# A change to a kernel

A Trainium2 kernel in raw Bass. Each change is traced through the code before it is run; then its result is given, and at the end why.

## The kernel

This version passes the check below. Parts that the changes do not touch are left out, as marked.

~~~python
import concourse.bass as bass
from concourse import mybir
from contextlib import ExitStack
F32 = mybir.dt.float32
BF16 = mybir.dt.bfloat16
I32 = mybir.dt.int32
ALU = mybir.AluOpType
ACT = mybir.ActivationFunctionType
AX = mybir.AxisListType
P = 128
B, S, D = 4, 512, 256
H, HD = 16, 16
TB = S // P
T = B * TB
KT = D // P
HG = 4
NG = H // HG
# ... lines 18 to 20 left out
LEAVES, HID, DEPTH = 16, 64, 4
NODES = LEAVES - 1
SETS = 3
SLOTS = T + LEAVES - 1
# ... lines 25 to 31 stand in the diff
PT_LAG, OUT_LAG = 3, 4
FIRST_Y = [42, 46]
# ... lines 34 to 46 left out
NU = len(MAX_UNITS)
assert NU == len(EXP_UNITS)
MAX_BANKS, EXP_BANKS = 2, 3
PV_LAG = 3
LOAD_LEAD = 3
WARM = {0: 10, 1: 6}
LEAD = 20
LN_STEPS = 14
ROUTE_STEPS = 9
# ... lines 56 to 62 stand in the diff
MINUS_AT = [13 - LEAD + 11 * n for n in range(1, 5)]
def build(nc, x, ctxt, g_x, g_f, wq, bq, wk, bk, wv, bv, wo, bo, trees, out):
    xr = x.rearrange("b (t p) d -> b p t d", p=P)
# ... lines 66 to 72 stand in the diff
        def sb(name, shape, dt=F32):
            return stack.enter_context(nc.sbuf_tensor(name, shape, dt))
        def pb(name, shape, dt=F32):
            return stack.enter_context(nc.psum_tensor(name, shape, dt))
        def sem(name):
            return stack.enter_context(nc.semaphore(name))
        X = sb("X", [P, T, D])
        XS = sb("XS", [P, T, D])
        XT = sb("XT", [P, KT, S])
# ... lines 82 to 91 left out
        VA = sb("VA", [P, 2, TB, VROW])
        PT = sb("PT", [P, 2, HG, SEEN])
        AT = sb("AT", [P, NG, S])
        OT = sb("OT", [P, 2, S])
        ident = sb("ident", [P, P])
        identb = sb("identb", [P, P], BF16)
# ... lines 98 to 100 left out
        trib = sb("trib", [P, P], BF16)
        onesb = sb("onesb", [P, P], BF16)
        ones32 = sb("ones32", [P, P])
# ... lines 104 to 109 stand in the diff
        rden = sb("rden", [P, TB * HG])
        nbb = sb("nbb", [P, SETS * NODES])
# ... lines 112 to 118 left out
        MX = sb("MX", [P, 2, NG, TB, HG])
# ... lines 120 to 123 left out
        POSI = sb("POSI", [P, T * SETS], I32)
        LEAFI = MX[:, :, :, :, :].rearrange("p n g t h -> p (n g t h)").bitcast(I32)[:, 0:NT]
        CX = [XS[:, TB * (B - 1):TB * B, :]] * (B - 1) + [Q32[:, 0:2, :].rearrange("p c (t d) -> p (c t) d", d=D)]
        pt0 = PT[:, 0, :, :].rearrange("p h s -> p (h s)")
        pt1 = PT[:, 1, :, :].rearrange("p h s -> p (h s)")
# ... lines 129 to 135 left out
        used = [0]
        def carve(region, cols, dt=F32):
            words = cols * (2 if dt == BF16 else 4) // 4
            used[0] += words
            part = region[:, used[0] - words:used[0]]
            return part if dt == F32 else part.bitcast(dt)
        vaf = VA[:, :, :, :].rearrange("p a t c -> p (a t c)")
        atf = AT[:, :, :].rearrange("p g s -> p (g s)")
        def va(n, t):
            return VA[:, n, t, 0:H * VW].rearrange("p (h c) -> p h c", c=VW)
        TS = T * SETS
        q32f = Q32[:, :, :].rearrange("p c s -> p (c s)")
# ... lines 148 to 177 stand in the diff
            return (YQ[t // (T // 2)][:, t % (T // 2), :], XS[:, t, :], YV[:, t, :])[s]
        YT = QK[:, 1, 1, :].bitcast(F32).rearrange("p (n s k c) -> p n s k c", n=2, s=2, k=KT)
# ... lines 180 to 185 left out
        ps_exp = pb("ps_exp", [P, EXP_BANKS, 512])
        ps_max = pb("ps_max", [P, MAX_BANKS, 512])
        ps_pv = pb("ps_pv", [P, 512])
        ps_a = pb("ps_a", [P, 512])
# ... lines 190 to 195 stand in the diff
        c_in = [sem(f"c_in{b}") for b in range(B)]
        w_in = [sem(f"w_in{n}") for n in range(4)]
        small_in = sem("small_in")
        bias_in = sem("bias_in")
        node_in = sem("node_in")
        consts = sem("consts")
        ones_in = sem("ones_in")
        bob_ready = sem("bob_ready")
# ... lines 204 to 208 left out
        xn_ready = sem("xn_ready")
# ... lines 210 to 213 left out
        first_out = [sem(f"first_out{n}") for n in range(2)]
        first_in = [sem(f"first_in{n}") for n in range(2)]
        qk_in = [sem(f"qk_in{n}") for n in range(2)]
        max_full, max_free = sem("max_full"), sem("max_free")
        mp_ready = sem("mp_ready")
        mt_in = [sem(f"mt_in{n}") for n in range(2)]
        exp_full, exp_free = sem("exp_full"), sem("exp_free")
        pv_done = sem("pv_done")
# ... lines 222 to 231 stand in the diff
        y_out = [sem(f"y_out{n}") for n in range(YSR)]
        u_in = [[sem(f"u_in{s}{b}") for b in range(B)] for s in range(SETS)]
        ta_full, ta_free, td_full, td_free = (sem(n) for n in ("ta_full", "ta_free", "td_full", "td_free"))
        s_full, s_max, s_exp, p_full, p_free, o_full, out_ready = (
            sem(n) for n in ("s_full", "s_max", "s_exp", "p_full", "p_free", "o_full", "out_ready"))
# ... lines 237 to 245 left out
        for b in range(B):
            ahead = b + 2 if b + 2 < B else None
# ... lines 248 to 280 left out
            return scratch[bank_of[what]]
# ... lines 282 to 296 stand in the diff
        block = stack.enter_context(nc.Block())
        @block.sync
        def _(sp):
            sp.dma_start(X[:, 0:TB, :], xr[0]).then_inc(x_in[0], 16)
            sp.dma_start(CX[0], cr[0]).then_inc(c_in[0], 16)
            for n, w in enumerate((wq, wk, wv, wo)):
                sp.dma_start(RAW[n], w.rearrange("(a p) d -> p a d", p=P)).then_inc(w_in[n], 16)
# ... lines 304 to 326 left out
            def bounce_in(b):
                if b >= 2:
                    sp.wait_ge(exp_full, NU * NG * (b - 1))
                for s, used in enumerate((Q_PARTS, K_PARTS)):
                    sp.wait_ge(parts_out[s], 32 * b)
# ... lines 332 to 334 left out
            def load_ctx(b):
                sp.wait_ge(a_full, turn["ct", b - 1, 0] + 1)
                sp.wait_ge(d_full, turn["ct", b - 1, 1] + 1)
                if b == B - 1:
# ... lines 339 to 350 stand in the diff
                if b + 3 < B:
# ... lines 352 to 357 stand in the diff
                        sp.dma_start(W1[:, LEAVES * 2 * HID * s:LEAVES * 2 * HID * (s + 1)].rearrange("p (l n) -> p l n", l=LEAVES),
                                     trees[s][2].rearrange("l (p j) h -> p l (j h)", j=2)).then_inc(w1_in, 16)
            for s in range(SETS):
                if s == 0:
                    sp.wait_ge(exp_full, NU * NG * B)
                if s == 2:
                    sp.wait_ge(pv_done, TB * NG * B)
                sp.dma_start(W2[s][0:HID, :].rearrange("p (l d) -> p l d", l=LEAVES),
                             trees[s][4].rearrange("l h d -> h l d")).then_inc(w2_in[s], 16)
# ... lines 367 to 383 stand in the diff
                    sp.wait_ge(y_free, r + 1)
                    sp.dma_start(ys_dram[r // PAIRS][rows(r), :].rearrange("(k p) d -> p k d", p=P),
                                 YS[:, r % YSR, 0:n, :]).then_inc(y_out[r % YSR], 16)
            for n in range(T):
                sp.wait_ge(out_ready, n + 1)
                sp.dma_start(outr[n // TB, :, n % TB, :], X[:, n, :]).then_inc(out_done, 16)
            sp.wait_ge(out_done, 16 * T)
        @block.gpsimd
        def _(pool):
            links = 0
            def link(ins):
                nonlocal links
                links += 1
                ins.then_inc(chain_pool, 1)
                pool.wait_ge(chain_pool, links)
# ... lines 399 to 437 left out
            def split(b):
                for c in (0, 2):
# ... lines 440 to 443 left out
                    nc.gpsimd.tensor_tensor(PARTS[:, c, 2, :], Q32[:, c, :], PARTS[:, c, 1, :],
                                            ALU.subtract).then_inc(parts_ready, 1)
# ... lines 446 to 451 stand in the diff
            pool.wait_ge(bob_ready, 1)
            for b in range(B):
                pool.wait_ge(xn_ready, XN1_TURN(b))
                xb = X[:, TB * b:TB * (b + 1), :]
# ... lines 456 to 473 stand in the diff
            def gather_y(s, t):
# ... lines 475 to 482 stand in the diff
                    pool.wait_ge(y_full, PAIRS * (s + 1) + 4 + t)
# ... lines 484 to 493 left out
        def _(act):
# ... lines 495 to 564 left out
            for b in range(B):
                for hg in range(NG):
# ... lines 567 to 569 left out
                    for u, (j, heads) in enumerate(EXP_UNITS):
# ... lines 571 to 579 left out
                        for m, at in enumerate(MINUS_AT):
                            if NG * b + m + 1 < NG * B:
                                if NU * hg + u == at + 1:
                                    evac_minus_max(NG * b + m + 1)
                                if NU * hg + u == at + 2:
                                    load_minus_max(NG * b + m + 1)
                        if b and NU * hg + u == AOT_AT + 1:
# ... lines 587 to 593 stand in the diff
                                evac_ct(b + 2)
# ... lines 595 to 602 left out
            evac(("x2t", B - 1, 0), XT[:, 0, :], ps_a[:, :])
            act.wait_ge(leaf_ready, 1)
            def evac_y(n):
# ... lines 606 to 618 stand in the diff
                r = i - 1
                if r >= 0:
                    leaf = [nc.scalar.value_load(LEAFI[0:1, j:j + 1], min_val=0, max_val=LEAVES - 1) for j in slots(r)]
                    act.wait_ge(h_full, r + 1)
                    if r >= 2:
                        act.wait_ge(y_full, r - 1)
                    for k, j in enumerate(slots(r)):
                        half = slice(HID * k, HID * (k + 1))
# ... lines 627 to 645 left out
        def _(pe):
            pe.wait_ge(consts, 2)
            def transposes(what, srcs, idn=ident, dt=F32):
                ps = claim(pe, what)
# ... lines 650 to 784 left out
            def node_scores_pe(b):
                ps = claim(pe, ("n", b, 0))
# ... lines 787 to 793 left out
                if b == B - 2:
                    for k in range(KT):
# ... lines 796 to 801 stand in the diff
            turn_x(0)
# ... lines 803 to 821 left out
            for b in range(B):
# ... lines 823 to 827 left out
                for n in range(NU * NG + (PV_LAG if b == B - 1 else 0)):
# ... lines 829 to 847 left out
                    for half in range(2):
                        if b and n == O_AT + half:
                            project_o(b - 1, [half])
                        if b + 2 < B:
# ... lines 852 to 857 left out
                            if n == K_AT + half:
                                project_k(b + 2, [half])
                    if b == 2 and n == X2T_LATE:
# ... lines 861 to 871 stand in the diff
            project_o(B - 1)
            hold(4)
# ... lines 874 to 895 stand in the diff
            def turn_y(n):
                b, s = divmod(n, 2)
                pe.wait_ge(u_in[s][b], 16 * TB)
                for k in range(KT):
                    if n:
                        pe.wait_ge((ta_free, td_free)[k], n)
                    for t in range(TB):
                        last = nc.tensor.transpose(ps_exp[:, k, P * t:P * (t + 1)],
                                                   y_rows(s, TB * b + t)[:, P * k:P * (k + 1)], ident[:, :])
# ... lines 905 to 935 stand in the diff
                if 0 <= r < NP:
                    for s in range(SETS):
                        if SLOTS * s in slots(r):
# ... lines 939 to 983 left out
        def _(dve):
            links = 0
            def link(ins):
                nonlocal links
                links += 1
                ins.then_inc(chain_dve, 1)
                dve.wait_ge(chain_dve, links)
# ... lines 991 to 1100 left out
            def normalise(b, hg):
# ... lines 1102 to 1107 left out
                nc.vector.tensor_tensor(
# ... lines 1109 to 1111 left out
                    ALU.mult).then_inc(d_free, 1)
            def evac_aot(b):
                evac(("aot", b, 1), copy(AOT[:, 1, :], ps_d[:, :]))
# ... lines 1115 to 1121 stand in the diff
                for u in halves:
                    ps, full, free = ((ps_a, a_full, a_free), (ps_d, d_full, d_free))[u]
                    pair = X[:, TB * b + 2 * u:TB * b + 2 * u + 2, :]
                    dve.wait_ge(full, turn["o", b, u] + 1)
                    nc.vector.scalar_tensor_tensor(
                        out=pair, in0=ps[:, :].rearrange("p (a s) -> p a s", a=KT), scalar=tg[:, 0:1], in1=pair,
                        op0=ALU.mult, op1=ALU.add).then_inc(free, 1)
# ... lines 1129 to 1147 left out
            def score_shift(b):
                lo, hi = TB * b, TB * (b + 1)
# ... lines 1150 to 1198 left out
            def route(first, last, step):
                lo, hi = SETS * first, SETS * last
                if step == 0:
                    dve.wait_ge(d_free, turn["n", last // TB - 1, 0] + 1)
                    if first == 0:
                        dve.wait_ge(parts_ready, parts_done(B - 1))
                    link(nc.vector.tensor_scalar(GO[:, lo:hi, :].rearrange("p n k -> p (n k)"),
                                                 SC[:, first:last, :].rearrange("p t n -> p (t n)"), 0.0, None, ALU.is_ge))
                elif step == 1:
                    link(nc.vector.tensor_copy(LV[0][:, lo:hi, 1], GO[:, lo:hi, 0]))
                elif step == 2:
                    link(nc.vector.tensor_scalar(LV[0][:, lo:hi, 0], GO[:, lo:hi, 0], -1.0, 1.0, ALU.mult, ALU.add))
                elif step < ROUTE_STEPS:
                    d, c = (step - 1) // 2, step % 2
                    child = LV[d][:, lo:hi, :].rearrange("p n (k c) -> p n k c", c=2)
                    if c:
                        link(nc.vector.tensor_tensor(child[:, :, :, 1], LV[d - 1][:, lo:hi, :],
                                                     GO[:, lo:hi, 2 ** d - 1:2 ** (d + 1) - 1], ALU.mult))
                    else:
                        link(nc.vector.tensor_tensor(child[:, :, :, 0], LV[d - 1][:, lo:hi, :], child[:, :, :, 1],
                                                     ALU.subtract))
                elif step < ROUTE_STEPS + last - first:
                    t = first + step - ROUTE_STEPS
                    if t == 0:
                        ins = nc.vector.tensor_copy(CUM[:, 0:w], sel[:, 0:w])
                    else:
                        ins = nc.vector.tensor_tensor(CUM[:, w * t:w * (t + 1)], CUM[:, w * (t - 1):w * t],
                                                      sel[:, w * t:w * (t + 1)], ALU.add)
                    if t == last - 1:
                        ins.then_inc(sel_ready, 1)
                        if last < T:
# ... lines 1230 to 1235 stand in the diff
                        maxima(NU * NG * b + k + LEAD)
# ... lines 1237 to 1266 left out
                    if b and k >= LN_AT[b]:
                        for step in range(LN_PER_UNIT):
                            second_norm(b - 1, LN_PER_UNIT * (k - LN_AT[b]) + step)
                    if b == 2 and k == X2T_LATE + 1:
# ... lines 1271 to 1283 stand in the diff
            for step in range(1, X2T_STEP):
# ... lines 1285 to 1294 left out
            def fin_row(r):
# ... lines 1296 to 1368 stand in the diff
                for n in range(2):
# ... lines 1370 to 1397 left out
def XN2_TURN(b):
    return [5, 6, 7, 8][b]
# ... lines 1400 to 1402 left out
def kernel(**inputs):
# ... lines 1404 to 1409 left out
    for name in _INS:
        a = _np.ascontiguousarray(inputs[name])
        arrays[f"in_{name}_dram"] = a
        args.append(nc.dram_tensor(f"in_{name}_dram", a.shape, _mybir.dt.from_np(a.dtype), kind="ExternalInput").ap())
# ... lines 1414 to 1418 left out
~~~

## The check

Each version is built for the chip and then run in the instruction-level simulator with its race detector on. The run must end, and the outputs must be finite and agree with the reference within bounds. A version can fail by a data race, a semaphore race, a deadlock, NaN or inf, wrong values, a read of memory that it has not written, or a refusal by the build. The simulator fills memory that was never written with NaN and refuses most reads of bytes that still belong to an earlier tile. The race detector takes semaphore waits and drains, with what follows from them, as order. Queue order serves between TensorE's matmuls and transposes, except in the row-tile case below; on another engine it does not order a compute instruction's write after an earlier compute instruction's read, whatever the distance. It also counts as data races, when nothing orders them, two engines on one PSUM bank and 32-partition quadrant, reads included; two matmuls from different row tiles of one tiling mode into one bank and quadrant; and two Pool instructions in which different Q7 cores both read or both write the same 16 partitions, the cores being counted from each operand's start partition. A wait on an engine's compute instruction covers its earlier compute instructions. Most reads of SBUF or PSUM bytes last written under another tensor's name are refused, padding included.

## Change 1, to the kernel above

~~~diff
--- before.py
+++ after.py
@@ -25,7 +25,9 @@
 NT = SETS * SLOTS
 PAIRS = (SLOTS + 1) // 2
 NP = SETS * PAIRS
-LOADS = T // 2
+EARLY = T - TB
+GXSR = 3
+ZERO_ROWS = SLOTS * P // 32
 GXR = 4
 YSR = 4
 PR_RING = 4
@@ -56,7 +58,8 @@
 NORM_AT = 16
 CT_AT, XT_AT, Q_AT, K_AT = 17, 19, 22, 24
 V_AT, AOT_AT, O_AT = 7, 11, 13
-LN_AT, X2T_AT, NODE_AT = [None, 27, 16, 16], 30, 34
+LN_AT, X2T_AT, NODE_AT = [None, 27, 16, 16], [None, None, 30, 28], [None, None, 34, 31]
+RANK_AT = 37
 X2T_LATE, NODE_LATE = 0, 2
 X2T_STEP = 5
 LN_PER_UNIT = 2
@@ -66,7 +69,7 @@
     cr = ctxt.rearrange("b (t p) d -> b p t d", p=P)
     outr = out.rearrange("b (t p) d -> b p t d", p=P)
     parts_dram = nc.dram_tensor("parts_dram", (B, 2, 3, D, S), BF16, kind="Internal").ap()
-    xs_dram = [nc.dram_tensor(f"xs_dram{s}", (B * S, D), F32, kind="Internal").ap() for s in range(SETS)]
+    xs_dram = [nc.dram_tensor(f"xs_dram{s}", (SLOTS * P, D), F32, kind="Internal").ap() for s in range(SETS)]
     ys_dram = [nc.dram_tensor(f"ys_dram{s}", (SLOTS * P, D), F32, kind="Internal").ap() for s in range(SETS)]
     stack = ExitStack()
     with stack:
@@ -104,6 +107,7 @@
         node_sum = sb("node_sum", [P, SETS * NODES])
         shift = sb("shift", [P, TB])
         iota_row = sb("iota_row", [P, P])
+        zeros = sb("zeros", [P, ZERO_ROWS * D // P])
         bias = sb("bias", [P, 2, KT])
         bvb = sb("bvb", [P, D])
         bob = sb("bob", [P, D])
@@ -148,30 +152,34 @@
         GO = carve(q32f, TS * NODES, BF16).rearrange("p (n k) -> p n k", k=NODES)
         LV = [carve(q32f, TS * 2 ** d, BF16).rearrange("p (n k) -> p n k", k=2 ** d) for d in (1, 2, 3, 4)]
         CUM = carve(q32f, TS * LEAVES, BF16)
+        RKA = carve(q32f, EARLY * SETS * LEAVES)
+        assert used[0] <= q32f.shape[1]
         used[0] = 0
-        ONE16 = carve(vaf, LEAVES)
-        TOT = carve(vaf, SETS * LEAVES)
-        CEND = carve(vaf, SETS * LEAVES)
-        BEG = carve(vaf, SETS * LEAVES)
-        POSF = carve(vaf, TS)
-        ENDS = carve(vaf, SETS * LEAVES)
-        LEAFOF = carve(vaf, TS)
-        LEAFF = carve(vaf, SETS * SLOTS)
-        assert used[0] <= vaf.shape[1] and SLOTS % 2
-        used[0] = 0
-        RK = carve(atf, TS * LEAVES)
+        RKB = carve(atf, TB * SETS * LEAVES)
+        OVER = carve(atf, TB * SETS * LEAVES)
+        LEQ = carve(atf, SETS * SLOTS * 2 * LEAVES, BF16)
+        LEAFF = carve(atf, SETS * SLOTS)
+        assert used[0] <= atf.shape[1] and SLOTS % 2
         used[0] = 0
         GX = Q32[:, :, :].rearrange("p c s -> p (c s)").rearrange("p (n k d) -> p n k d", n=GXR, k=2)
-        GXS = XT[:, :, :].rearrange("p k s -> p (k s)").rearrange("p (n k a c) -> p n k a c", n=2, k=2, a=2)
-        GXT = carve(pt1, T * D)
+        GXS = carve(pt1, GXSR * 2 * D).rearrange("p (n k a c) -> p n k a c", n=GXSR, k=2, a=2)
         W1S = carve(pt1, 2 * 2 * 2 * HID).rearrange("p (n k d) -> p n k d", n=2, k=2)
         HT = carve(pt1, 2 * 2 * P).rearrange("p (n k d) -> p n k d", n=2, k=2)
         assert used[0] <= pt1.shape[1]
         used[0] = 0
         partsf = PARTS[:, :, :, :].rearrange("p c n s -> p (c n s)").bitcast(F32)
-        LEQ = carve(partsf, SETS * SLOTS * LEAVES, BF16)
-        POSY = carve(partsf, TS, I32)
+        ONE16 = carve(partsf, LEAVES)
+        COUNT = carve(partsf, SETS * LEAVES, I32)
+        PAGES = carve(partsf, SETS * LEAVES)
+        MORE = carve(partsf, SETS * LEAVES)
+        FIRST = carve(partsf, SETS * LEAVES)
+        ROOM = carve(partsf, SETS * LEAVES)
+        BACK = carve(partsf, SETS * LEAVES)
+        STEP = carve(partsf, SETS * LEAVES)
+        ENDS = carve(partsf, SETS * 2 * LEAVES)
+        POSF = carve(partsf, TS)
         YS = carve(partsf, YSR * 2 * D).rearrange("p (n k d) -> p n k d", n=YSR, k=2)
+        assert used[0] <= partsf.shape[1]
         YQ = [region[:, 0:T // 2 * D].rearrange("p (t d) -> p t d", d=D) for region in (vaf, atf)]
         YV = QK[:, 1, 0, :].bitcast(F32).rearrange("p (t d) -> p t d", t=T)
         def y_rows(s, t):
@@ -190,6 +198,8 @@
         ps_d = pb("ps_d", [P, 512])
         def ps_y(i):
             return ps_a if i % 2 == 0 else ps_d
+        def ps_xt(u):
+            return ps_pv[:, :] if u % 2 == 0 else ps_exp[:, 2, :]
         def ps_prt(n):
             return ps_pv[:, :] if n % 2 == 0 else ps_exp[:, 2, :]
         x_in = [sem(f"x_in{b}") for b in range(B)]
@@ -222,10 +232,12 @@
         ot_ready = sem("ot_ready")
         out_done = sem("out_done")
         xs_out = [sem(f"xs_out{s}") for s in range(SETS)]
+        zero_ready = sem("zero_ready")
+        xs_zero = [sem(f"xs_zero{s}") for s in range(SETS)]
         w1_in = sem("w1_in")
         w2_in = [sem(f"w2_in{n}") for n in range(SETS)]
-        sel_ready, rank_full, pos_ready, leaf_ready, pos_y_ready = (
-            sem(n) for n in ("sel_ready", "rank_full", "pos_ready", "leaf_ready", "pos_y_ready"))
+        sel_ready, rank_full, pos_ready, leaf_ready = (
+            sem(n) for n in ("sel_ready", "rank_full", "pos_ready", "leaf_ready"))
         gx_in = [sem(f"gx_in{n}") for n in range(GXR)]
         xt_full, xt_free, h_full, w1_ready, ht_free, y_full, y_free = (
             sem(n) for n in ("xt_full", "xt_free", "h_full", "w1_ready", "ht_free", "y_full", "y_free"))
@@ -282,15 +294,6 @@
         def slots(p):
             first = SLOTS * (p // PAIRS) + 2 * (p % PAIRS)
             return [first] if p % PAIRS == PAIRS - 1 else [first, first + 1]
-        def turned_at(u):
-            s, n = divmod(u, LOADS)
-            return max(0, n - 1) if s == 0 else PAIRS * (s - 1) + LOADS + 5 + n
-        turns = {}
-        for u in range(SETS * LOADS):
-            turns.setdefault(turned_at(u), []).append(u)
-        loads = {}
-        for u in range(SETS * LOADS):
-            loads.setdefault(max(0, turned_at(u) - LOAD_LEAD), []).append(u)
         def rows(p):
             first = 2 * P * (p % PAIRS)
             return slice(first, first + P * len(slots(p)))
@@ -339,12 +342,19 @@
                     sp.wait_ge(parts_ready, parts_done(b - 1))
                     sp.wait_ge(parts_dve, parts_done(b - 1))
                 sp.dma_start(CX[b], cr[b]).then_inc(c_in[b], 16)
+            def fill_rows(s):
+                if s == 0:
+                    sp.wait_ge(zero_ready, 1)
+                each = ZERO_ROWS * D // P
+                sp.dma_start(xs_dram[s].rearrange("r d -> (r d)").rearrange("(p n e) -> p n e", p=P, e=each),
+                             zeros[:, :].unsqueeze(1).to_broadcast([P, SLOTS * P // ZERO_ROWS, each])).then_inc(xs_zero[s], 16)
             load_ctx(1)
             bounce_out(0)
             first_bounce_in()
             bounce_out(1)
             load_ctx(2)
             bounce_in(1)
+            fill_rows(0)
             for b in range(B):
                 if b + 2 < B:
                     bounce_out(b + 2)
@@ -352,6 +362,7 @@
                     load_ctx(b + 3)
                 if b + 2 < B:
                     bounce_in(b + 2)
+                    fill_rows(b + 1)
                 if b == B - 2:
                     sp.wait_ge(exp_full, NU * NG * (B - 1))
                     for s in range(SETS):
@@ -367,17 +378,22 @@
                 sp.dma_start(W2[s][HID + 1:P, :].rearrange("p (l d) -> p l d", l=LEAVES),
                              trees[s][4][:, 1:HID, :].rearrange("l h d -> h l d")).then_inc(w2_in[s], 16)
                 sp.dma_start(W2[s][HID:HID + 1, :], trees[s][5].rearrange("(a l) d -> a (l d)", a=1)).then_inc(w2_in[s], 16)
+            def load_rows(u):
+                k = len(slots(u))
+                if u == 0:
+                    sp.wait_ge(pos_ready, 3)
+                if u % PAIRS == 0:
+                    sp.wait_ge(xs_out[u // PAIRS], 16 * T)
+                if u >= GXR:
+                    sp.wait_ge(xt_full, u - GXR + 1)
+                sp.dma_start(GX[:, u % GXR, 0:k, :],
+                             xs_dram[u // PAIRS][rows(u), :].rearrange("(k p) d -> p k d", p=P)
+                             ).then_inc(gx_in[u % GXR], 16)
+            for u in range(LOAD_LEAD):
+                load_rows(u)
             for i in range(NP + GXR + 1):
-                for u in loads.get(i, []):
-                    s, n = divmod(u, LOADS)
-                    if u == 0:
-                        sp.wait_ge(pos_y_ready, 1)
-                    sp.wait_ge(xs_out[s], 16 * T)
-                    if u >= GXR:
-                        sp.wait_ge(xt_full, u - GXR + 1)
-                    sp.dma_start(GX[:, u % GXR, :, :],
-                                 xs_dram[s][2 * P * n:2 * P * (n + 1), :].rearrange("(k p) d -> p k d", p=P)
-                                 ).then_inc(gx_in[u % GXR], 16)
+                if i + LOAD_LEAD < NP:
+                    load_rows(i + LOAD_LEAD)
                 r = i - GXR - 1
                 if r >= 0:
                     n = len(slots(r))
@@ -446,6 +462,7 @@
                     pool.wait_ge(parts_ready, parts_done(b, c))
             split(0)
             split(1)
+            nc.gpsimd.memset(zeros[:, :], 0.0).then_inc(zero_ready, 1)
             pool.wait_ge(small_in, 16 * SMALLS)
             pool.wait_ge(tanh_done, 1)
             nc.gpsimd.tensor_scalar(bob[:, :], bob[:, :], tg[:, 0:1], None, ALU.mult).then_inc(bob_ready, 1)
@@ -456,18 +473,28 @@
                 nc.gpsimd.tensor_tensor(xb, xb, bob[:, :].unsqueeze(1).to_broadcast([P, TB, D]), ALU.add).then_inc(xb_ready, 1)
                 if b + 2 < B:
                     split(b + 2)
+            def scatter(s, t):
+                c = t * SETS + s
+                if t == 0:
+                    pool.wait_ge(xs_zero[s], 16)
+                nc.gpsimd.indirect_dma_start(
+                    out=xs_dram[s][:, :], out_offset=bass.IndirectOffsetOnAxis(ap=POSI[:, c:c + 1], axis=0),
+                    in_=XS[:, t, :], in_offset=None).then_inc(xs_out[s], 16)
+            pool.wait_ge(xn_ready, XN2_TURN(B - 2))
+            pool.wait_ge(pos_ready, 1)
+            for t in range(EARLY):
+                scatter(0, t)
             pool.wait_ge(xn_ready, XN2_TURN(B - 1))
-            for s in range(SETS):
-                pool.wait_ge(pos_ready, 1 if s == 0 else 2)
+            pool.wait_ge(pos_ready, 2)
+            for t in range(EARLY, T):
+                scatter(0, t)
+            pool.wait_ge(pos_ready, 3)
+            for s in range(1, SETS):
                 for t in range(T):
-                    c = t * SETS + s
-                    if s:
-                        ahead = t // 2 - 2 if s == 1 else 10 + 3 * t // 4
-                        if ahead > 0:
-                            pool.wait_ge(h_full, ahead)
-                    nc.gpsimd.indirect_dma_start(
-                        out=xs_dram[s][:, :], out_offset=bass.IndirectOffsetOnAxis(ap=POSI[:, c:c + 1], axis=0),
-                        in_=XS[:, t, :], in_offset=None).then_inc(xs_out[s], 16)
+                    ahead = t // 2 - 2 if s == 1 else 10 + 3 * t // 4
+                    if ahead > 0:
+                        pool.wait_ge(h_full, ahead)
+                    scatter(s, t)
             def stored(s):
                 for n in range(YSR):
                     pool.wait_ge(y_out[n], 16 * len(range(n, PAIRS * (s + 1), YSR)))
@@ -475,8 +502,8 @@
                 c = t * SETS + s
                 nc.gpsimd.indirect_dma_start(
                     out=y_rows(s, t), out_offset=None, in_=ys_dram[s][:, :],
-                    in_offset=bass.IndirectOffsetOnAxis(ap=POSY[:, c:c + 1], axis=0)).then_inc(u_in[s][t // TB], 16)
-            pool.wait_ge(pos_y_ready, 1)
+                    in_offset=bass.IndirectOffsetOnAxis(ap=POSI[:, c:c + 1], axis=0)).then_inc(u_in[s][t // TB], 16)
+            pool.wait_ge(leaf_ready, 1)
             for s in range(2):
                 stored(s)
                 for t in range(T if s == 0 else 2 * TB):
@@ -587,7 +614,7 @@
                             evac_aot(b - 1)
                         if b == 2 and NU * hg + u == X2T_LATE + 1:
                             evac(("x2t", 0, 0), XT[:, 0, :], ps_a[:, :])
-                        if b >= 2 and NU * hg + u == X2T_AT + 2:
+                        if b >= 2 and NU * hg + u == X2T_AT[b] + 2:
                             evac(("x2t", b - 1, 0), XT[:, 0, :], ps_a[:, :])
                         if b + 2 < B:
                             if NU * hg + u == CT_AT + 1:
@@ -606,13 +633,13 @@
                 act.wait_ge(ta_full, n + 1)
                 nc.scalar.activation(YT[:, n // 2 % 2, n % 2, 0, :], ps_exp[:, 0, :], ACT.Copy).then_inc(ta_free, 1)
             for i in range(NP + 1):
-                for u in turns.get(i, []):
-                    s, n = divmod(u, LOADS)
-                    act.wait_ge(xt_full, u + 1)
-                    if s:
-                        act.wait_ge(w1_ready, PAIRS * (s - 1) + LOADS + n + 1)
-                    nc.scalar.activation(GXT[:, D * (T - 2 - 2 * n):D * (T - 2 * n)], ps_exp[:, u % 2, :], ACT.Copy
-                                         ).then_inc(xt_free, 1)
+                if i < NP:
+                    k = len(slots(i))
+                    act.wait_ge(xt_full, i + 1)
+                    if i >= GXSR:
+                        act.wait_ge(h_full, i - GXSR + 1)
+                    nc.scalar.activation(GXS[:, i % GXSR, 0:k, :, :].rearrange("p k a c -> p (k a c)"),
+                                         ps_xt(i)[:, 0:k * D], ACT.Copy).then_inc(xt_free, 1)
                 for n in range(2):
                     if i == FIRST_Y[n] + 1:
                         evac_y(n)
@@ -796,6 +823,23 @@
                         last = nc.tensor.matmul(ps[:, w * TB:w * (TB + 1)], ones32[:, :], NODET[:, k, :],
                                                 start=(k == 0), stop=(k == KT - 1))
                 last.then_inc(d_full, 1)
+            w = SETS * LEAVES
+            sel = LV[3].rearrange("p n k -> p (n k)")
+            def ranks(ps, first, last):
+                nc.tensor.matmul(ps, trib[:, :], sel[:, w * first:w * last], start=True, stop=False,
+                                 skip_group_check=True)
+                lo = 0 if first else 1
+                nc.tensor.matmul(ps[:, w * lo:w * (last - first)], onesb[:, :],
+                                 CUM[:, w * (first + lo - 1):w * (last - 1)], start=False, stop=True,
+                                 skip_group_check=True)
+            def early_ranks():
+                pe.wait_ge(sel_ready, 1)
+                pe.wait_ge(max_free, NU * NG * B)
+                ranks(ps_max[:, 0, 0:T // 2 * w], 0, T // 2)
+                ranks(ps_max[:, 1, 0:(EARLY - T // 2) * w], T // 2, EARLY)
+                nc.tensor.matmul(ps_max[:, 1, (EARLY - T // 2) * w:(EARLY - T // 2 + 1) * w], onesb[:, :],
+                                 CUM[:, w * (EARLY - 1):w * EARLY], start=True, stop=True,
+                                 skip_group_check=True).then_inc(rank_full, 1)
             turn_ctx(0)
             turn_w(0)
             turn_w(1)
@@ -861,11 +905,14 @@
                         second_norm_pe(0)
                     if b == 2 and n == NODE_LATE:
                         node_scores_pe(0)
-                    if b >= 2 and n == X2T_AT:
+                    if b >= 2 and n == X2T_AT[b]:
                         second_norm_pe(b - 1)
-                    if b >= 2 and n == NODE_AT:
+                    if b >= 2 and n == NODE_AT[b]:
                         node_scores_pe(b - 1)
+                    if b == B - 1 and n == RANK_AT:
+                        early_ranks()
             by_token(B - 1, NG - 1)
+            pe.wait_ge(pos_ready, 1)
             hold(2)
             turn_ao(B - 1)
             hold(3)
@@ -874,22 +921,10 @@
             second_norm_pe(B - 1)
             hold(3)
             node_scores_pe(B - 1)
-            w = SETS * LEAVES
-            sel = LV[3].rearrange("p n k -> p (n k)")
-            def rank(half):
-                ps = ps_exp[:, half, 0:T // 2 * w]
-                nc.tensor.matmul(ps, trib[:, :], sel[:, T // 2 * w * half:T // 2 * w * (half + 1)], start=True,
-                                 stop=False, skip_group_check=True)
-                lo = w if half == 0 else 0
-                nc.tensor.matmul(ps[:, lo:T // 2 * w], onesb[:, :],
-                                 CUM[:, T // 2 * w * half + lo - w:T // 2 * w * (half + 1) - w], start=False,
-                                 stop=True, skip_group_check=True)
-            pe.wait_ge(sel_ready, 1)
             pe.wait_ge(exp_free, NU * NG * B)
-            rank(0)
             pe.wait_ge(sel_ready, 2)
-            rank(1)
-            nc.tensor.matmul(ps_exp[:, 2, 0:w], onesb[:, :], CUM[:, w * (T - 1):w * T], start=True,
+            ranks(ps_exp[:, 0, 0:TB * w], EARLY, T)
+            nc.tensor.matmul(ps_exp[:, 1, 0:w], onesb[:, :], CUM[:, w * (T - 1):w * T], start=True,
                              stop=True).then_inc(rank_full, 1)
             pe.wait_ge(w1_in, 48)
             pe.wait_ge(leaf_ready, 1)
@@ -905,31 +940,32 @@
                     last.then_inc((ta_full, td_full)[k], 1)
             leaf = {}
             for i in range(NP + 2):
-                for u in turns.get(i, []):
-                    pe.wait_ge(gx_in[u % GXR], 16 * (u // GXR + 1))
-                    if u >= 2:
-                        pe.wait_ge(xt_free, u - 1)
-                    for k in range(2):
+                if i < NP:
+                    pe.wait_ge(gx_in[i % GXR], 16 * (i // GXR + 1))
+                    if i >= 2:
+                        pe.wait_ge(xt_free, i - 1)
+                    for k in range(len(slots(i))):
                         for a in range(2):
-                            last = nc.tensor.transpose(ps_exp[:, u % 2, D * (1 - k) + P * a:D * (1 - k) + P * (a + 1)],
-                                                       GX[:, u % GXR, k, a:D:2], ident[:, :])
+                            last = nc.tensor.transpose(ps_xt(i)[:, D * k + P * a:D * k + P * (a + 1)],
+                                                       GX[:, i % GXR, k, a:D:2], ident[:, :])
                     last.then_inc(xt_full, 1)
                 for n in range(2):
                     if i == FIRST_Y[n]:
                         turn_y(n)
                 for _ in range(WARM.get(i, 0)):
-                    nc.tensor.matmul(ps_pv[:, :], identb[:, :], onesb[:, :].unsqueeze(1).to_broadcast([P, TB, P]),
+                    nc.tensor.matmul(ps_exp[:, 0, :], identb[:, :], onesb[:, :].unsqueeze(1).to_broadcast([P, TB, P]),
                                      start=True, stop=True)
                 r = i - 1
                 if 0 <= r < NP:
                     leaf[r] = [nc.tensor.value_load(LEAFI[0:1, j:j + 1], min_val=0, max_val=LEAVES - 1) for j in slots(r)]
                     pe.wait_ge(w1_ready, r + 1)
+                    pe.wait_ge(xt_free, r + 1)
                     if r >= 2:
                         pe.wait_ge(ht_free, r - 1)
                     for a in range(2):
                         for k in range(len(slots(r))):
                             last = nc.tensor.matmul(ps_max[HID * k:HID * (k + 1), r % 2, 0:P],
-                                                    W1S[:, r % 2, k, HID * a:HID * (a + 1)], GXS[:, r % 2, k, a, :],
+                                                    W1S[:, r % 2, k, HID * a:HID * (a + 1)], GXS[:, r % GXSR, k, a, :],
                                                     start=(a == 0), stop=(a == 1), skip_group_check=True)
                     last.then_inc(h_full, 1)
                 r = i - 2
@@ -1115,7 +1151,6 @@
             def evac_back(b, halves=range(2)):
                 dve.wait_ge(tanh_done, 1)
                 if b == B - 1:
-                    nc.vector.memset(ONE16, 1.0)
                     link(nc.vector.memset(HT[HID:P, :, :, :], 0.0))
                     link(nc.vector.memset(HT[HID:HID + 1, :, :, :], 1.0))
                 dve.wait_ge(xb_ready, b + 1)
@@ -1230,6 +1265,88 @@
                             dve.wait_ge(sel_ready, 1)
                     else:
                         link(ins)
+            sel4 = LV[3].rearrange("p (t s) k -> p t s k", s=SETS)
+            posf, posi = (v.rearrange("p (t s) -> p t s", s=SETS) for v in (POSF, POSI[:, :]))
+            ends = ENDS.rearrange("p (s n k) -> p s n k", s=SETS, n=2)
+            def of_leaf(v, lo, hi, tiles):
+                return v.rearrange("p (s k) -> p s k", s=SETS)[:, lo:hi, :].unsqueeze(1).to_broadcast(
+                    [P, tiles, hi - lo, LEAVES])
+            def by_tile(v, tiles):
+                return v.rearrange("p (t s k) -> p t s k", t=tiles, s=SETS)
+            def count_pages(total):
+                link(nc.vector.tensor_scalar(COUNT, total, float(P - 1), None, ALU.add))
+                link(nc.vector.tensor_scalar(COUNT, COUNT, 7, None, ALU.arith_shift_right))
+            def store_places(rank4, first, last, lo, hi):
+                at = slice(first, last)
+                link(nc.vector.tensor_tensor(rank4, rank4, sel4[:, at, lo:hi, :], ALU.mult))
+                link(nc.vector.tensor_reduce(posf[:, at, lo:hi], rank4, AX.X, ALU.add))
+                nc.vector.tensor_copy(posi[:, at, lo:hi], posf[:, at, lo:hi]).then_inc(pos_ready, 1)
+            def early_places():
+                w, half = SETS * LEAVES, T // 2
+                nc.vector.memset(ONE16, 1.0)
+                dve.wait_ge(rank_full, 1)
+                count_pages(ps_max[:, 1, (EARLY - half) * w:(EARLY - half + 1) * w])
+                link(nc.vector.tensor_copy(PAGES, COUNT))
+                for s in range(SETS):
+                    last = nc.vector.tensor_tensor_scan(ends[:, s, 0, :], ONE16, PAGES[:, LEAVES * s:LEAVES * (s + 1)],
+                                                        0.0, ALU.mult, ALU.add)
+                link(last)
+                link(nc.vector.tensor_tensor(FIRST.rearrange("p (s k) -> p s k", s=SETS), ends[:, :, 0, :],
+                                             PAGES.rearrange("p (s k) -> p s k", s=SETS), ALU.subtract))
+                rank4 = by_tile(RKA, EARLY)
+                for lo, hi, ps in ((0, half, ps_max[:, 0, 0:half * w]), (half, EARLY, ps_max[:, 1, 0:(EARLY - half) * w])):
+                    last = nc.vector.scalar_tensor_tensor(
+                        out=rank4[:, lo:hi], in0=of_leaf(FIRST, 0, SETS, hi - lo), scalar=float(P), op0=ALU.mult,
+                        op1=ALU.add, in1=by_tile(ps, hi - lo))
+                link(last)
+                store_places(rank4, 0, EARLY, 0, SETS)
+                link(nc.vector.tensor_scalar(ROOM, PAGES, float(P), None, ALU.mult))
+                for s in range(SETS):
+                    last = nc.vector.tensor_scalar(BACK[:, LEAVES * s:LEAVES * (s + 1)],
+                                                   FIRST[:, LEAVES * s:LEAVES * (s + 1)],
+                                                   ends[:, s, 0, LEAVES - 1:LEAVES], None, ALU.subtract)
+                link(last)
+            def late_places():
+                w = SETS * LEAVES
+                ps = by_tile(ps_exp[:, 0, 0:TB * w], TB)
+                rank4, over = by_tile(RKB, TB), by_tile(OVER, TB)
+                dve.wait_ge(rank_full, 2)
+                count_pages(ps_exp[:, 1, 0:w])
+                nc.vector.tensor_tensor(STEP, COUNT, BACK, ALU.add)
+                link(nc.vector.tensor_tensor(MORE, COUNT, PAGES, ALU.subtract))
+                for s in range(SETS):
+                    last = nc.vector.tensor_tensor_scan(ends[:, s, 1, :], ONE16, MORE[:, LEAVES * s:LEAVES * (s + 1)],
+                                                        0.0, ALU.mult, ALU.add)
+                link(last)
+                link(nc.vector.tensor_tensor(STEP.rearrange("p (s k) -> p s k", s=SETS), ends[:, :, 1, :],
+                                             STEP.rearrange("p (s k) -> p s k", s=SETS), ALU.subtract))
+                for lo, hi in ((0, 1), (1, SETS)):
+                    nc.vector.scalar_tensor_tensor(
+                        out=rank4[:, :, lo:hi, :], in0=of_leaf(FIRST, lo, hi, TB), scalar=float(P), op0=ALU.mult,
+                        op1=ALU.add, in1=ps[:, :, lo:hi, :])
+                    link(nc.vector.tensor_tensor(over[:, :, lo:hi, :], ps[:, :, lo:hi, :], of_leaf(ROOM, lo, hi, TB), ALU.is_ge))
+                    link(nc.vector.tensor_tensor(over[:, :, lo:hi, :], over[:, :, lo:hi, :], of_leaf(STEP, lo, hi, TB), ALU.mult))
+                    link(nc.vector.scalar_tensor_tensor(
+                        out=rank4[:, :, lo:hi, :], in0=over[:, :, lo:hi, :], scalar=float(P), op0=ALU.mult, op1=ALU.add,
+                        in1=rank4[:, :, lo:hi, :]))
+                    store_places(rank4[:, :, lo:hi, :], EARLY, T, lo, hi)
+            def leaf_list():
+                for s in range(SETS):
+                    last = nc.vector.tensor_scalar(ends[:, s, 1, :], ends[:, s, 1, :], ends[:, s, 0, LEAVES - 1:LEAVES],
+                                                   None, ALU.add)
+                link(last)
+                leq = LEQ.rearrange("p (s n k) -> p s n k", s=SETS, n=SLOTS)
+                for s in range(SETS):
+                    last = nc.vector.tensor_tensor(
+                        leq[:, s], ENDS[:, 2 * LEAVES * s:2 * LEAVES * (s + 1)].unsqueeze(1).to_broadcast(
+                            [P, SLOTS, 2 * LEAVES]),
+                        iota_row[:, 0:SLOTS].unsqueeze(2).to_broadcast([P, SLOTS, 2 * LEAVES]), ALU.is_le)
+                link(last)
+                each = LEQ.rearrange("p (n k) -> p n k", k=2 * LEAVES)
+                link(nc.vector.tensor_reduce(LEAFF, each, AX.X, ALU.add))
+                link(nc.vector.scalar_tensor_tensor(out=LEAFF, in0=each[:, :, LEAVES - 1], scalar=-float(LEAVES),
+                                                    in1=LEAFF, op0=ALU.mult, op1=ALU.add))
+                nc.vector.tensor_scalar(LEAFI, LEAFF, float(LEAVES - 1), None, ALU.min).then_inc(leaf_ready, 1)
             for b in range(B):
                 for k in range(NU * NG + (PV_LAG if b == B - 1 else 0)):
                     if k < NU * NG:
@@ -1271,13 +1388,15 @@
                         evac(("x2t", 0, 1), copy(XT[:, 1, :], ps_d[:, :]))
                     if b == 2 and k == NODE_LATE + 1:
                         evac_scores(0)
-                    if b >= 2 and k == X2T_AT + 2:
+                    if b >= 2 and k == X2T_AT[b] + 2:
                         evac(("x2t", b - 1, 1), copy(XT[:, 1, :], ps_d[:, :]))
-                    if b >= 2 and k == NODE_AT + 2:
+                    if b >= 2 and k == NODE_AT[b] + 2:
                         evac_scores(b - 1)
-                    if b == B - 1 and k > NODE_AT + 2:
-                        for step in range(3):
-                            route(0, T - TB, 3 * (k - NODE_AT - 3) + step)
+                    if b == B - 1 and k == NODE_AT[b] + 3:
+                        for step in range(ROUTE_STEPS + EARLY):
+                            route(0, EARLY, step)
+                    if b == B - 1 and k == RANK_AT + 1:
+                        early_places()
             normalise(B - 1, NG - 1)
             evac_aot(B - 1)
             evac_back(B - 1)
@@ -1296,73 +1415,25 @@
                 dve.wait_ge(o_full, r + 1)
                 nc.vector.scalar_tensor_tensor(out=X[:, r, :], in0=ps_y(r)[:, 0:D], scalar=rd[:, r, 1:2],
                                                in1=X[:, r, :], op0=ALU.mult, op1=ALU.add).then_inc(out_ready, 1)
-            dve.wait_ge(rank_full, 1)
-            link(nc.vector.tensor_copy(TOT, ps_exp[:, 2, 0:w]))
-            for s in range(SETS):
-                lo, hi = LEAVES * s, LEAVES * (s + 1)
-                last = nc.vector.tensor_tensor_scan(CEND[:, lo:hi], ONE16, TOT[:, lo:hi], 0.0, ALU.mult, ALU.add)
-            link(last)
-            link(nc.vector.tensor_tensor(BEG, CEND, TOT, ALU.subtract))
-            rank4 = RK.rearrange("p (t s k) -> p t s k", t=T, s=SETS)
-            sel4 = LV[3].rearrange("p (t s) k -> p t s k", s=SETS)
-            posf, posi = (v.rearrange("p (t s) -> p t s", s=SETS) for v in (POSF, POSI[:, :]))
-            for lo, hi in ((0, 1), (1, SETS)):
-                first = BEG.rearrange("p (s k) -> p s k", s=SETS)[:, lo:hi, :]
-                for half in range(2):
-                    at = slice(T // 2 * half, T // 2 * (half + 1))
-                    last = nc.vector.scalar_tensor_tensor(
-                        out=rank4[:, at, lo:hi, :], in0=first.unsqueeze(1).to_broadcast([P, T // 2, hi - lo, LEAVES]),
-                        scalar=1.0, op0=ALU.mult, op1=ALU.add,
-                        in1=ps_exp[:, half, 0:T // 2 * w].rearrange("p (t s k) -> p t s k", t=T // 2, s=SETS)[:, :, lo:hi, :])
-                link(last)
-                link(nc.vector.tensor_tensor(rank4[:, :, lo:hi, :], rank4[:, :, lo:hi, :], sel4[:, :, lo:hi, :], ALU.mult))
-                link(nc.vector.tensor_reduce(posf[:, :, lo:hi], rank4[:, :, lo:hi, :], AX.X, ALU.add))
-                nc.vector.tensor_copy(posi[:, :, lo:hi], posf[:, :, lo:hi]).then_inc(pos_ready, 1)
-            leaf_row = iota_row[:, 0:LEAVES]
-            link(nc.vector.tensor_scalar(LEAFOF[:, 0:LEAVES], leaf_row, 1.0 / P, None, ALU.add))
-            for s in range(SETS):
-                lo, hi = LEAVES * s, LEAVES * (s + 1)
-                last = nc.vector.scalar_tensor_tensor(out=ENDS[:, lo:hi], in0=CEND[:, lo:hi], scalar=1.0 / P,
-                                                      in1=LEAFOF[:, 0:LEAVES], op0=ALU.mult, op1=ALU.add)
-            link(last)
-            leq = LEQ.rearrange("p (s n k) -> p s n k", s=SETS, n=SLOTS)
-            for s in range(SETS):
-                last = nc.vector.tensor_tensor(
-                    leq[:, s], ENDS[:, LEAVES * s:LEAVES * (s + 1)].unsqueeze(1).to_broadcast([P, SLOTS, LEAVES]),
-                    iota_row[:, 0:SLOTS].unsqueeze(2).to_broadcast([P, SLOTS, LEAVES]), ALU.is_le)
-            link(last)
-            link(nc.vector.tensor_reduce(LEAFF, LEQ.rearrange("p (n k) -> p n k", k=LEAVES), AX.X, ALU.add))
-            nc.vector.scalar_tensor_tensor(
-                out=LEAFI.rearrange("p (s n) -> p s n", s=SETS),
-                in0=iota_row[:, 0:SLOTS].unsqueeze(1).to_broadcast([P, SETS, SLOTS]), scalar=1.0 - T,
-                in1=LEAFF.rearrange("p (s n) -> p s n", s=SETS), op0=ALU.add, op1=ALU.max).then_inc(leaf_ready, 1)
-            link(nc.vector.tensor_tensor(RK.rearrange("p (n k) -> p n k", k=LEAVES), LV[3],
-                                         leaf_row.unsqueeze(1).to_broadcast([P, TS, LEAVES]), ALU.mult))
-            link(nc.vector.tensor_reduce(LEAFOF, RK.rearrange("p (n k) -> p n k", k=LEAVES), AX.X, ALU.add))
-            nc.vector.scalar_tensor_tensor(out=POSY, in0=LEAFOF, scalar=float(P), in1=POSF, op0=ALU.mult,
-                                           op1=ALU.add).then_inc(pos_y_ready, 1)
+            late_places()
+            leaf_list()
             dve.wait_ge(leaf_ready, 1)
             dve.wait_ge(w1_in, 48)
             def leaves_of(i):
-                return [nc.vector.value_load(LEAFI[0:1, j:j + 1], min_val=max(0, j % SLOTS - T + 1),
-                                             max_val=min(LEAVES - 1, j % SLOTS)) for j in slots(i)]
+                return [nc.vector.value_load(LEAFI[0:1, j:j + 1], min_val=0, max_val=LEAVES - 1)
+                        for j in slots(i)]
             def evac_y(n):
                 dve.wait_ge(td_full, n + 1)
                 nc.vector.tensor_copy(YT[:, n // 2 % 2, n % 2, 1, :], ps_exp[:, 1, :]).then_inc(td_free, 1)
             leaf = leaves_of(0)
             for i in range(NP + Y_LAG):
                 if i < NP:
-                    s, n = divmod(i, PAIRS)
+                    s = i // PAIRS
                     if i >= 2:
                         dve.wait_ge(h_full, i - 1)
                     for k in range(len(slots(i))):
-                        nc.vector.tensor_copy(W1S[:, i % 2, k, :],
+                        last = nc.vector.tensor_copy(W1S[:, i % 2, k, :],
                                               W1[:, bass.ds(leaf[k] * (2 * HID) + LEAVES * 2 * HID * s, 2 * HID)])
-                    dve.wait_ge(xt_free, LOADS * s + min(n, LOADS - 1) + 1)
-                    for k in range(len(slots(i))):
-                        last = nc.vector.tensor_copy(
-                            GXS[:, i % 2, k, :, :].rearrange("p a c -> p (a c)"),
-                            GXT[:, bass.ds(leaf[k] * D + D * (T - 1 - 2 * n - k), D)])
                     last.then_inc(w1_ready, 1)
                     if i + 1 < NP:
                         leaf = leaves_of(i + 1)
~~~

### Trace

1. Hunks in order.
- Constants: LOADS out; EARLY=12, GXSR=3, ZERO_ROWS=124 in. X2T_AT and NODE_AT become lists; RANK_AT=37.
- `xs_dram` grows to SLOTS*P=3968 rows; `zeros` is a new SBUF tensor.
- Carves change in q32f, atf, pt1 and partsf, and those in vaf go, as do GXT and POSY.
- `ps_xt` uses ps_pv and ps_exp bank 2.
- Semaphores: zero_ready and xs_zero in, pos_y_ready out.
- SP: `fill_rows`, `load_rows`. Pool: memset, split scatters, gathers indexed by POSI.
- ACT: PSUM is copied straight to GXS.
- PE: early ranks in ps_max, late ranks in ps_exp 0 and 1, transposes in ps_xt, WARM into ps_exp 0.
- DVE: early_places, late_places, leaf_list; GXS copies removed.

2. Do the carves fit?
- q32f: GO 360, LV 48+96+192+384, CUM 384, RKA 12*48=576; the sum is 2040. `GX` with 4*2*256=2048 words spans Q32, so 2040 fits.
- atf: 192+192+1488+93=1965 of 2048.
- pt1: 1536+512+512=2560; the old carve took 5120 and passed its assert.
- partsf: 16+7*48+96+48=496, plus YS 2048, gives 2544 of 4*3*512/2=3072.
- `zeros` adds 992 bytes per partition; the total cannot be formed here.

3. Zero fill: each=124*256/128=248 and 3968/124=32, and 128*32*248=3968*256. The shapes agree. Pool's memset increments zero_ready, which SP awaits at s=0. The memset follows split(1), so bounce_in(1) does not depend on it. Sets 1 and 2 are filled at b=0 and b=1. Each first scatter waits `xs_zero[s], 16`. Padding rows are therefore zero and not NaN.

4. Are the early ranks indexed rightly? `ranks(ps_max[:, 0, ...], 0, 8)` has lo=1: columns 48:384 add CUM[0:336]. `ranks(..., 8, 12)` has lo=0: columns 0:192 add CUM[336:528]. The total uses CUM[528:576] into columns 192:240 of bank 1. Its start clears written bits in that bank, but the Trainium skill's PSUM page says data stays, and no later matmul accumulates there before the read. CUM up to t=11 is ready: ROUTE_STEPS+EARLY=21 steps reach t=11, where sel_ready is incremented.

5. Can ps_max be overwritten or collide? PE waits `max_free, NU * NG * B`. DVE's maxima run LEAD=20 units ahead, so those frees come well before n=37. DVE reads both banks before pos_ready 1, and PE executes `pe.wait_ge(pos_ready, 1)` before the holds. The bodies of hold and by_token are left out; by_token alone precedes that wait, and no printed line puts it in ps_max.

6. Is there a cycle there? sel_ready comes from DVE at k=34, PE ranks at n=37, DVE waits rank_full at k=38. DVE needs PE n=37, and PE needs only earlier DVE work. No cycle appears. X2T_AT[3]=28 follows the norm, which takes 9 units from 16; evacuation at 30, nodes at 31, scores at 33 and routing at 34 keep the claim order.

7. Early DVE writes to PARTS and Q32: do earlier readers remain? bounce_in waits parts_out before loading QK. By k=38 of b=3 the maxima have depended on that batch's QK, so the DMA reads of PARTS are ordered. Route step 0 also waits `parts_ready, parts_done(B - 1)`. ONE16 is set by memset without a link, but the following links cover it before the scan. No hazard is left here.

8. Page arithmetic. Let E be the early page total. STEP ends as MOREend-(COUNT+FIRST-E). An overflowing place is 128*(FIRST+STEP)+rank = 128*(E+MOREend-COUNT)+rank. The wanted value, with MORE=COUNT-PAGES, is 128*(E+MOREend-MORE-PAGES)+rank, which is the same. Non-overflowing ranks stay in the early pages. Total pages per set are at most 16+15=31.
- The leaf list counts 32 ends; past E, the 16 early ends are all counted and `-float(LEAVES)` removes them. Unused slots give 16, capped to 15. That matches the bounds of value_load.

9. Legality: `COUNT` takes fp32 plus 127 as int32, then shifts int32 by 7; integers are below 2^24. Each two-input DVE operation has only one PSUM input: `ps` beside FIRST or ROOM. PSUM is only read. All start on partition 0, so no quadrant mismatch arises.

10. DVE links in late_places: STEP's first write is covered by the link on MORE. The over chain is linked; rank4's first write is covered by the link on over. store_places links product and reduction. The second trip touches other slices. leaf_list rewrites `ends[:, s, 1, :]` after STEP's linked read. Order is held by links, not by the queue.

11. pos_ready takes 1 from early_places, 2 and 3 from late_places. Pool waits 1 for t<12 of set 0, 2 for t=12..15, 3 for sets 1 and 2. SP's first GX load waits 3, after the last reads of LV, CUM and RKA; PE's rank reads precede through rank_full 2. leaf_list touches no Q32.

12. Load ring. u=4 waits xt_full 1, u=47 waits 44, so slot u%4 is read. Set 1's u=16 is issued at i=13 and needs scatters gated by h_full 5 at most. Set 2's u=32 at i=29 needs h_full 21. Both counts lie behind SP's place, so neither blocks.

13. GXS ring. ACT at i=3 waits h_full 1, freeing slot 0; at i=47, h_full 45 covers r=44. PE waits `xt_free, r + 1` before reading. ps_xt(i) waits xt_free i-1, so bank i-2 is drained. At i=0 PE transposes with nothing to free. The first writes to ps_pv follow `leaf_ready`, after DVE's normalise, and bank 2 follows exp_free.

14. Does WARM in ps_exp 0 meet DVE reading the late ranks? PE has already waited leaf_ready 1, issued after late_places. turn_y at i=42 and 46 uses banks 0 and 1; transposes use ps_pv and bank 2, so these do not meet. ps_prt shares the transpose banks; its printed users are absent. The last h matmul waits xt_free 48, so a use after the loop is clear.

15. pt1 moves HT to words 2048 to 2560, where PT held probabilities. The memset in evac_back(B-1) follows normalise(B-1, NG-1) and evac_aot, whose PE work follows the last PV. GXS writes by ACT follow leaf_ready through xt_full. Clear.

16. Gathers: YQ[1] overlays RKB, LEQ and LEAFF; Pool waits leaf_ready, carried by the last reader of LEAFF. Set 1's gather overwrites XS: stored(1) includes pair 31, stored after SP waited xs_out[2]. POSI matches the padded rows of ys_dram, all of which are written.

17. Weighing: no fault was met. The riskiest new access is early_places reading ps_max beside a working PE, closed by `pe.wait_ge(pos_ready, 1)`. Left-out claim, hold and ps_prt lines remain the uncertainty. The forecast is a pass.

Verdict before the run: it passes the check (chance of passing: 81 in 100).

### Result

The version passed the check.

## Why change 1 passed

A near version produced NaN or inf:

~~~text
NonfiniteError: xs_dram0 has 5888 nan elements, 8.984375%
~~~

From that version to this one:

~~~diff
--- before.py
+++ after.py
@@ -28,4 +28,5 @@
 EARLY = T - TB
 GXSR = 3
+ZERO_ROWS = SLOTS * P // 32
 GXR = 4
 YSR = 4
@@ -107,4 +108,5 @@
         shift = sb("shift", [P, TB])
         iota_row = sb("iota_row", [P, P])
+        zeros = sb("zeros", [P, ZERO_ROWS * D // P])
         bias = sb("bias", [P, 2, KT])
         bvb = sb("bvb", [P, D])
@@ -231,4 +233,6 @@
         out_done = sem("out_done")
         xs_out = [sem(f"xs_out{s}") for s in range(SETS)]
+        zero_ready = sem("zero_ready")
+        xs_zero = [sem(f"xs_zero{s}") for s in range(SETS)]
         w1_in = sem("w1_in")
         w2_in = [sem(f"w2_in{n}") for n in range(SETS)]
@@ -339,4 +343,10 @@
                     sp.wait_ge(parts_dve, parts_done(b - 1))
                 sp.dma_start(CX[b], cr[b]).then_inc(c_in[b], 16)
+            def fill_rows(s):
+                if s == 0:
+                    sp.wait_ge(zero_ready, 1)
+                each = ZERO_ROWS * D // P
+                sp.dma_start(xs_dram[s].rearrange("r d -> (r d)").rearrange("(p n e) -> p n e", p=P, e=each),
+                             zeros[:, :].unsqueeze(1).to_broadcast([P, SLOTS * P // ZERO_ROWS, each])).then_inc(xs_zero[s], 16)
             load_ctx(1)
             bounce_out(0)
@@ -345,4 +355,5 @@
             load_ctx(2)
             bounce_in(1)
+            fill_rows(0)
             for b in range(B):
                 if b + 2 < B:
@@ -352,4 +363,5 @@
                 if b + 2 < B:
                     bounce_in(b + 2)
+                    fill_rows(b + 1)
                 if b == B - 2:
                     sp.wait_ge(exp_full, NU * NG * (B - 1))
@@ -451,4 +463,5 @@
             split(0)
             split(1)
+            nc.gpsimd.memset(zeros[:, :], 0.0).then_inc(zero_ready, 1)
             pool.wait_ge(small_in, 16 * SMALLS)
             pool.wait_ge(tanh_done, 1)
@@ -463,4 +476,6 @@
             def scatter(s, t):
                 c = t * SETS + s
+                if t == 0:
+                    pool.wait_ge(xs_zero[s], 16)
                 nc.gpsimd.indirect_dma_start(
                     out=xs_dram[s][:, :], out_offset=bass.IndirectOffsetOnAxis(ap=POSI[:, c:c + 1], axis=0),
~~~

It holds because the holes that the new layout leaves are filled before they are read. Each leaf now gets whole 128-row pages, `xs_dram` has 31*128 = 3968 rows per set, and the 16 scatters of a set write only 16*128 = 2048 of them. `load_rows` nevertheless fetches whole pages. The lines that keep it right are `fill_rows`, which stores `zeros` over all 3968 rows, and `pool.wait_ge(xs_zero[s], 16)` in `scatter`. That wait makes the zeros land before the rows. The Trainium skill's DMA page supplies the ordering rule: a DMA that must follow another needs its completion semaphore.

The near version has the same holes, with no `zeros`, no `fill_rows` and no `xs_zero` wait. Its message names `xs_dram0`: 5888 elements are 23 rows of 256, and 5888 / 8.984375% = 65536 elements, or 256 rows, the size of one two-page load. Likely the reader is an early `load_rows` of set 0; the message does not name the instruction. The deciding rule comes from the check: memory never written holds NaN. What the fill without its wait would give is not run.

On a chip. No chip run of this version is shown, and a pass in the simulator leaves that open.

The trace in hindsight. Step 3 decided it: it recounted 128*32*248 = 3968*256 and closed the padding rows with the fill and the wait, which the near run bears out.

False: step 5, "by_token alone precedes that wait". PE's loop goes on after n = 37; DVE acts at `RANK_AT + 1` = 38 over the same printed range, so at least trip 38 also lies between. The conclusion survives in the run.

Step 2's 3072 words for PARTS rest on a shape not printed; the build's assert passed. Steps 5 and 14 rested on left-out hold, by_token and `ps_prt` lines; the pass settles those doubts for the simulator only, and it also settles the open space sum for `zeros`.

To carry over. When a scatter into DRAM is changed to padded pages that are loaded whole, count the rows written against the rows loaded. Find the fill for the rest, and the completion wait that puts the fill before the scatter.
